# A change to a kernel

A Trainium2 kernel in raw Bass. Each change is traced through the code before it is run; then its result is given, and at the end why.

## The inputs

From the reference program:

~~~python
kernel_name = 'mk_cond_resid_d2_seqx_r2_b4e9fa'
~~~

The reference program's inputs, by name, type and shape:

~~~text
x: float32 [8, 512, 512]
cond_256: float32 [8, 128]
mask_SxS_bk1: bool [512, 512]
L0_cond_Wq: float32 [512, 512]
L0_cond_Wk: float32 [512, 512]
L0_cond_Wv: float32 [512, 512]
L0_cond_Wo: float32 [512, 512]
L0_cond_rms_scale: float32 [512]
L0_cond_Wc: float32 [1024, 128]
L0_cond_bc: float32 [1024]
L1_cond_q_right: float32 [4, 128]
L1_cond_spectral_gate: float32 [1, 1, 1, 128]
~~~

## The kernel

This version passes the check below. Parts that the changes do not touch are left out, as marked.

~~~python
from contextlib import ExitStack
import concourse.bass as bass
from concourse import mybir
ALU = mybir.AluOpType
ACT = mybir.ActivationFunctionType
AX_X = mybir.AxisListType.X
F32 = mybir.dt.float32
F32R = mybir.dt.float32r
BF16 = mybir.dt.bfloat16
U8 = mybir.dt.uint8
P = 128
B, S, E = 8, 512, 512
H, D = 16, 32
C = 128
KC = E // P
TC = S // P
HG = P // D
# ... lines 18 to 29 stand in the diff
def f32(ap):
# ... lines 31 to 54 stand in the diff
        def sem(name):
            return ctx.enter_context(nc.semaphore(name))
        x_raw = [raw[:, 0], raw[:, 1]]
        w_raw = [raw[:, 2], raw[:, 3]]
# ... lines 59 to 61 left out
        x_lo = sb("x_lo", [P, 2, KC, S], F32R)
        qk_hi = [late[:, j, :].bitcast(F32R) for j in range(4)]
        qk_lo = [late[:, 4 + j, :].bitcast(F32R) for j in range(4)]
        v_out = sb("v_out", [P, 4, E], F32)
# ... lines 66 to 73 stand in the diff
        nan_part = sb("nan_part", [P, 1], F32)
# ... lines 75 to 82 left out
        mod = sb("mod", [B, 2 * E], F32)
        quat = sb("quat", [P, 12, C], F32)
        square = sb("square", [P, 12, C], F32)
# ... lines 86 to 88 left out
        left = w_raw[0].rearrange("p k (i d) -> p k i d", i=4)
        right = w_raw[1].rearrange("p k (j d) -> p k j d", j=4)
        mod_ps = ctx.enter_context(nc.psum_tensor("mod_ps", [P, 3, 512], F32))
        loaded = sem("loaded")
# ... lines 93 to 107 left out
        v_stored = [sem(f"v_stored{i}") for i in range(4)]
# ... lines 109 to 115 stand in the diff
            def load_x(b, p):
                sp.dma_start(x_raw[p], xT[b].rearrange("(k p) t -> p k t", p=P)).then_inc(x_in[p], 16)
            def load_w(n):
                sp.dma_start(w_raw[n % 2], wT[W_ORDER[n]].rearrange("(k p) e -> p k e", p=P)).then_inc(w_in[n % 2], 16)
            for k in range(KC):
                sp.dma_start(w_raw[0][:, k], wT[W_ORDER[0]][k * P:(k + 1) * P, :]).then_inc(first_in[k], 16)
                sp.dma_start(x_raw[0][:, k], xT[0, k * P:(k + 1) * P, :]).then_inc(first_in[k], 16)
            load_w(1)
# ... lines 124 to 130 stand in the diff
            sp.dma_start(gate_b[:, :], gate.partition_broadcast(P)).then_inc(loaded, 16)
            sp.dma_start(wc[:, :], wcT).then_inc(loaded, 16)
            sp.dma_start(bc8[:, :], bc.partition_broadcast(B)).then_inc(loaded, 16)
            sp.dma_start(rms8[:, :], rms_scale.partition_broadcast(B)).then_inc(loaded, 16)
# ... lines 135 to 140 left out
            def store_qk(b, which, g):
                sp.wait_ge(qk_lo_ready, QKT * b + NG * which + g + 1)
                to = scr["qk"[which]][b * NG + g]
# ... lines 144 to 174 left out
        def _(act):
# ... lines 176 to 183 left out
            def batch(b, p, more, first=False):
# ... lines 185 to 192 left out
                for m in range(QKT):
# ... lines 194 to 196 left out
                    act.activation(qk_hi[m % 4], proj[:, m % 4, :], ACT.Copy,
                                   scale=QSCALE if m < NG else 1.0).then_inc(qk_hi_ready, 1)
# ... lines 199 to 212 left out
        def _(dve):
# ... lines 214 to 234 left out
            done = [0]
            def link(ins):
                done[0] += 1
                ins.then_inc(dve_step, 1)
# ... lines 239 to 245 stand in the diff
            link(dve.tensor_scalar(row_nan[:, :], row_nan[:, :], 0.0, None, ALU.mult))
            dve.tensor_reduce(nan_part[:, :], row_nan[:, :], AX_X, ALU.add).then_inc(nan_ready, 1)
            dve.wait_ge(sig_exp, 1)
            link(dve.tensor_scalar(c_sig[:, :], c_sig[:, :], 1.0, None, ALU.add))
            link(dve.reciprocal(c_sig[:, :], c_sig[:, :]))
            dve.tensor_tensor(c_silu[:, :], cT[:, :], c_sig[:, :], ALU.mult).then_inc(silu_ready, 1)
# ... lines 252 to 263 left out
        def _(pe):
            def passes(out, hi, lo, other_hi, other_lo, first=False):
                for k in range(KC):
# ... lines 267 to 270 left out
                    last = pe.matmul(out, lo(k), other_hi(k), start=False, stop=(k == KC - 1))
                last.then_inc(projected, 1)
            def batch(b, p, first=False):
                for c in range(VT):
# ... lines 275 to 279 left out
                    passes(proj[:, c, :], lambda k: x_hi[:, p, k, t], lambda k: x_lo[:, p, k, t],
                           lambda k: w_hi[2][:, k, :], lambda k: w_lo[2][:, k, :],
                           first=first and c == 0)
# ... lines 283 to 305 left out
        def _(pool):
            done = [0]
            def link(ins):
                done[0] += 1
                ins.then_inc(pool_step, 1)
                pool.wait_ge(pool_step, done[0])
# ... lines 312 to 343 left out
            for k in range(4):
                for j in range(4):
                    q, sign = by_right[k][j]
                    last = pool.tensor_scalar(right[:, k, j, :], quat[:, 8 + q, :], float(sign), 0.0, ALU.mult, ALU.add)
            link(last)
            for k in range(4):
                to = rot if k == 0 else term
                for j in range(4):
                    last = pool.tensor_tensor(to[:, j], left[:, k], right[:, k, j, :].unsqueeze(1).to_broadcast([P, 4, C]),
                                              ALU.mult)
                link(last)
                if k > 0:
                    link(pool.tensor_tensor(rot[:, :, :, :], rot[:, :, :, :], term[:, :, :, :], ALU.add))
# ... lines 357 to 363 stand in the diff
        def ps(name, shape):
# ... lines 365 to 382 stand in the diff
        x_s = late[:, 4:6, :]
        scaled = sb("scaled", [P, E])
        junk = sb("junk", [P, E], BF16)
# ... lines 386 to 390 left out
        tail_inv_rms = sb("tail_inv_rms", [P, TC])
# ... lines 392 to 414 stand in the diff
        scaled_ready = sem("scaled_ready")
# ... lines 416 to 437 stand in the diff
        tail_mean, tail_rstd = sem("tail_mean"), sem("tail_rstd")
        tail_shifted, tail_summed = sem("tail_shifted"), sem("tail_summed")
# ... lines 440 to 464 stand in the diff
                sp.dma_start(mod[:, b % 2], mod_scr[b].partition_broadcast(P)).then_inc(mod_in[b % 2], 16)
            def load_x(b, c):
                if TC * b + c >= 2:
                    sp.wait_ge(rotated, TC * b + c - 1)
                sp.dma_start(x_s[:, c % 2], x[b, c * P:(c + 1) * P, :]).then_inc(x_in[c % 2], 16)
# ... lines 470 to 502 stand in the diff
            for j in range(2):
                sp.wait_ge(stored[j], 16 * CHUNKS // 2)
            for c in range(TC):
# ... lines 506 to 644 stand in the diff
                    dve.wait_ge(mod_in[b % 2], 16 * (b // 2 + 1))
                dve.wait_ge(squared, m + 1)
                if m > 0:
                    dve.wait_ge(summed, m)
                dve.tensor_tensor(scaled[:, :], y_ps[:, :], mod[:, b % 2, E:], ALU.mult).then_inc(scaled_ready, 1)
            def residual(m):
                c = m % TC
                dve.wait_ge(scaled_ready, m + 1)
                dve.wait_ge(rstd_ready, m + 1)
# ... lines 654 to 694 stand in the diff
                dve.wait_ge(tail_mixed, i + 1)
                dve.tensor_tensor(tail_mix[:, 0:2, :], tail_mix[:, 0:2, :], tail_mix[:, 2:4, :],
                                  ALU.add).then_inc(tail_paired, 1)
                dve.wait_ge(tail_paired, i + 1)
# ... lines 699 to 718 stand in the diff
            for c in (2, 3):
# ... lines 720 to 738 stand in the diff
                if m > 0:
                    act.wait_ge(squared, m)
                if m >= 2:
# ... lines 742 to 776 stand in the diff
                if c == 0:
                    pool.wait_ge(mod_in[b % 2], 16 * (b // 2 + 1))
                pool.wait_ge(x_in[c % 2], 16 * (m // 2 + 1))
                pool.tensor_tensor(x_s[:, c % 2], x_s[:, c % 2], mod[:, b % 2, 0:E], ALU.add).then_inc(shifted, 1)
# ... lines 781 to 786 stand in the diff
                if m >= 2:
                    pool.wait_ge(summed, m - 1)
                pool.tensor_tensor(rstd[:, c % 2:c % 2 + 1], mean_sq[:, c % 2:c % 2 + 1], neg_half[:, :],
                                   ALU.pow).then_inc(rstd_ready, 1)
            def rotate(m):
                c = m % TC
                pool.wait_ge(summed, m + 1)
                if m >= 2:
                    pool.wait_ge(stored[c % 2], 16 * (m // 2))
                if m >= 1:
                    pool.wait_ge(rotated, m)
                rotation_products(pool, mix, x_s[:, c % 2]).then_inc(mixing, 1)
                pool.wait_ge(mixing, m + 1)
                pool.tensor_tensor(mix[:, 0:2, :], mix[:, 0:2, :], mix[:, 2:4, :], ALU.add).then_inc(paired, 1)
                pool.wait_ge(paired, m + 1)
# ... lines 802 to 811 stand in the diff
                    split(u - 1)
                if u > NG:
# ... lines 814 to 822 stand in the diff
                    pool.tensor_tensor(tail_x[c], tail_x[c], mod[:, 1, 0:E], ALU.add).then_inc(tail_shifted, 1)
                cols = slice(2 * pair, 2 * pair + 2)
                pool.wait_ge(tail_squared, 2 * pair + 2)
                pool.tensor_scalar(tail_mean_sq[:, cols], tail_sum_sq[:, cols], 1.0 / E, RMS_EPS,
                                   ALU.mult, ALU.add).then_inc(tail_mean, 1)
                pool.wait_ge(tail_mean, pair + 1)
# ... lines 829 to 842 stand in the diff
    with ExitStack() as ctx:
# ... lines 844 to 850 stand in the diff
            pass
# ... lines 852 to 860 stand in the diff
    from concourse.bass_utils import run_bass_kernel_spmd
    def laid(a):
        return np.ascontiguousarray(a)
    nc = bacc.Bacc("TRN2", target_bir_lowering=False, num_devices=1)
    x, cond = np.asarray(inputs["x"]), np.asarray(inputs["cond_256"])
    arrays = {
        "x": laid(x),
        "xT": laid(x.transpose(0, 2, 1)),
# ... lines 869 to 875 stand in the diff
        "woT": laid(np.asarray(inputs["L0_cond_Wo"]).T),
        "rms_scale": laid(inputs["L0_cond_rms_scale"]),
        "wcT": laid(np.asarray(inputs["L0_cond_Wc"]).T),
        "bc": laid(inputs["L0_cond_bc"]),
        "q_right": laid(np.asarray(inputs["L1_cond_q_right"]).reshape(-1)),
        "gate": laid(np.asarray(inputs["L1_cond_spectral_gate"]).reshape(-1)),
    }
# ... lines 883 to 889 stand in the diff
    return r.results[0]["out_0"]
~~~

## The check

Each version is built for the chip and then run in the instruction-level simulator with its race detector on. The run must end, and the outputs must be finite and agree with the reference within bounds. A version can fail by a data race, a semaphore race, a deadlock, NaN or inf, wrong values, a read of memory that it has not written, or a refusal by the build. The simulator fills memory that was never written with NaN and refuses most reads of bytes that still belong to an earlier tile.

## Change 1, to the kernel above

~~~diff
--- before.py
+++ after.py
@@ -18,12 +18,12 @@
 NG = H // HG
 U = B * NG
 TILES = TC * HG
-RB = 3
-RING, BANKS = 12, 3
-AHEAD, TURN_AFTER = 23, 18
-VALUE_AT, PROJECT_AT, SQUARE_AT = 3, 8, 15
-RESCALE_AT, SUMS_AT, VALUES_AT, RESIDUAL_AT = 5, 6, 7, 12
-PAIR_AT, TOTAL_AT = (1, 9), (12, 4)
+N = U * TILES
+RING, SLOTS = 12, HG + 1
+SCORE_AHEAD, MASK_AHEAD, EXP_AHEAD = 10, 6, 4
+VALUE_AT, SCALE_AT, PROJECT_AT = 2, 2, 3
+NORM_AT, INVERT_AT, RESCALE_AT, RESIDUAL_AT, SQUARE_AT = 4, 0, 1, 2, 0
+BURST, SKIPS = 4, (4, 9, 14)
 MASKED = 1e30
 QSCALE = -float(D) ** -0.5
 RMS_EPS, NORM_EPS = 1e-6, 1e-8
@@ -31,24 +31,21 @@
     return ap.bitcast(F32)
 class Rows:
     def __init__(self, nc, ctx, scr):
-        self.q = [ctx.enter_context(nc.sbuf_tensor(f"q_rows{i}", [P, HG, S], F32R)) for i in range(2)]
-        self.k = [ctx.enter_context(nc.sbuf_tensor(f"k_rows{i}", [P, HG, S], F32R)) for i in range(2)]
-        self.q_in = [ctx.enter_context(nc.semaphore(f"q_in{i}")) for i in range(RB)]
-        self.k_in = [ctx.enter_context(nc.semaphore(f"k_in{i}")) for i in range(RB)]
+        self.q = ctx.enter_context(nc.sbuf_tensor("q_rows", [P, 2, HG, S], F32R))
+        self.k = ctx.enter_context(nc.sbuf_tensor("k_rows", [P, 2, HG, S], F32R))
+        self.q_in = [ctx.enter_context(nc.semaphore(f"q_in{i}")) for i in range(2)]
+        self.k_in = [ctx.enter_context(nc.semaphore(f"k_in{i}")) for i in range(2)]
         self.scr = scr
-    def add_third(self, nc, ctx):
-        self.q.append(ctx.enter_context(nc.sbuf_tensor("q_rows2", [P, HG, S], F32R)))
-        self.k.append(ctx.enter_context(nc.sbuf_tensor("k_rows2", [P, HG, S], F32R)))
     def load(self, sp, u):
-        p = u % RB
-        for r in range(3):
+        p = u % 2
+        for r in range(4):
             rows = slice(r * D, (r + 1) * D)
-            sp.dma_start(f32(self.q[p][rows]),
+            sp.dma_start(f32(self.q[rows, p]),
                          self.scr["q"][u, r % 2].rearrange("(i d) t -> d i t", d=D)).then_inc(self.q_in[p], 16)
-            sp.dma_start(f32(self.k[p][rows]),
+            sp.dma_start(f32(self.k[rows, p]),
                          self.scr["k"][u, r // 2].rearrange("(i d) t -> d i t", d=D)).then_inc(self.k_in[p], 16)
-def projections(nc, xT, wT, scr, raw, rows, late, qk_stored, wo_hi, wo_lo, mask, maskT, condT, cond, wcT, bc, rms_scale,
-                q_right, gate, mod_scr, mask_bias, maskT_bias, rot, ident):
+def projections(nc, xT, wT, scr, raw, rows, late, qk_stored, wo_hi, wo_lo, mask, condT, cond, wcT, bc, rms_scale,
+                q_right, gate, mod_scr, mask_bias, rot, ident):
     with ExitStack() as ctx:
         def sb(name, shape, dt):
             return ctx.enter_context(nc.sbuf_tensor(name, shape, dt))
@@ -66,8 +63,6 @@
         proj = ctx.enter_context(nc.psum_tensor("proj", [P, 4, 512], F32))
         mask_words = sb("mask_words", [P, TC, S // 4], mybir.dt.int32)
         mask_u8 = mask_words[:, :, :].bitcast(U8)
-        maskT_words = sb("maskT_words", [P, TC, S // 4], mybir.dt.int32)
-        maskT_u8 = maskT_words[:, :, :].bitcast(U8)
         row_least = sb("row_least", [P, TC], F32)
         row_open = sb("row_open", [P, TC], F32)
         row_nan = sb("row_nan", [P, TC], F32)
@@ -109,7 +104,7 @@
         VT, QKT = TC, 2 * NG
         TASKS = VT + QKT
         W_ORDER = (2, 0, 1, 3)
-        LOADED = 16 * 9
+        LOADED = 16 * 8
         block = ctx.enter_context(nc.Block())
         @block.sync
         def _(sp):
@@ -124,7 +119,6 @@
             sp.wait_ge(first_lo, 2 * KC)
             load_w(2)
             sp.dma_start(mask_words[:, :, :], mask.rearrange("(c p) t -> p c t", p=P)).then_inc(loaded, 16)
-            sp.dma_start(maskT_words[:, :, :], maskT.rearrange("(c p) t -> p c t", p=P)).then_inc(loaded, 16)
             sp.dma_start(cT[:, :], condT).then_inc(loaded, 16)
             sp.dma_start(quat[:, 0:8, :], cond.partition_broadcast(P)).then_inc(loaded, 16)
             sp.dma_start(quat[:, 8:12, :], q_right.partition_broadcast(P)).then_inc(loaded, 16)
@@ -239,7 +233,6 @@
                 dve.wait_ge(dve_step, done[0])
             dve.wait_ge(loaded, LOADED)
             link(dve.tensor_scalar(mask_bias[:, :, :], mask_u8, MASKED, None, ALU.mult))
-            link(dve.tensor_scalar(maskT_bias[:, :, :], maskT_u8, MASKED, None, ALU.mult))
             link(dve.tensor_reduce(row_least[:, :], mask_bias[:, :, :], AX_X, ALU.min))
             link(dve.tensor_scalar(row_open[:, :], row_least[:, :], MASKED / 2, None, ALU.is_lt))
             link(dve.reciprocal(row_nan[:, :], row_open[:, :]))
@@ -357,7 +350,7 @@
             for i in range(4):
                 last = pool.tensor_scalar(rot[:, i, i, :], rot[:, i, i, :], 1.0, 1.0, ALU.mult, ALU.add)
             last.then_inc(rot_ready, 1)
-def attention(nc, x, scr, rows, late, qk_stored, mod_scr, out, mask_bias, maskT_bias, rot, ident, wo_hi, wo_lo):
+def attention(nc, x, scr, rows, late, qk_stored, mod_scr, out, mask_bias, rot, ident, wo_hi, wo_lo):
     with ExitStack() as ctx:
         def sb(name, shape, dt=F32):
             return ctx.enter_context(nc.sbuf_tensor(name, shape, dt))
@@ -365,18 +358,15 @@
             return ctx.enter_context(nc.psum_tensor(name, shape, F32))
         def sem(name):
             return ctx.enter_context(nc.semaphore(name))
-        rows.add_third(nc, ctx)
         v_sb = sb("v_sb", [P, 2, TC, E])
-        weights = sb("weights", [P, RING, S])
-        least = sb("least", [P, 2, TC, HG])
-        least_parts = sb("least_parts", [P, TC, P])
-        least_rows = sb("least_rows", [2 * HG, S])
-        pair_sum = sb("pair_sum", [P, HG, S])
-        ones = sb("ones", [P, D])
-        sums_T = sb("sums_T", [P, S // D, D])
-        inv = sb("inv", [P, S // D])
+        probs = sb("probs", [P, RING, S])
+        turned_probs = sb("turned_probs", [P, SLOTS, TC, S])
+        den = sb("den", [P, 2, HG, TC])
+        least = sb("least", [P, 2, TILES])
+        inv = sb("inv", [P, HG, TC])
+        inv_d = sb("inv_d", [P, TC, HG, D])
         inv_T = sb("inv_T", [P, S])
-        o_T = sb("o_T", [P, 2, S])
+        o_T = sb("o_T", [P, S])
         o_hi = sb("o_hi", [P, 2, NG, S], F32R)
         o_lo = sb("o_lo", [P, 2, NG, S], F32R)
         mod = sb("mod_b", [P, 2, 2 * E])
@@ -392,23 +382,20 @@
         neg_half = sb("minus_half", [P, 1])
         mix = late[:, 0:4, :]
         acc = late[:, 6:8, :]
-        row_ps = ps("row_ps", [P, 2, 512])
-        score_ps = ps("score_ps", [P, BANKS, 512])
+        score_ps = ps("score_ps", [P, 4, 512])
+        turn_ps = ps("turn_ps", [P, 2, 512])
         value_ps = ps("value_ps", [P, 512])
-        sum_ps = ps("sum_ps", [P, 512])
         y_ps = ps("y_ps", [P, 512])
         v_in = [sem(f"v_in{i}") for i in range(2)]
         mod_in = [sem(f"mod_in{i}") for i in range(2)]
         x_in = [sem(f"xc_in{i}") for i in range(2)]
         stored = [sem(f"stored{i}") for i in range(2)]
-        least_in = [sem(f"least_in{i}") for i in range(RB)]
-        consts_set, minus_set, banks_set = sem("consts_set"), sem("minus_set"), sem("banks_set")
-        row_filled, row_taken = sem("row_filled"), sem("row_taken")
-        hi_split, parts_ready = sem("hi_split"), sem("parts_ready")
-        mask_set, scored, exped = sem("mask_set"), sem("scored"), sem("exped")
-        valued, paired_up, totalled = sem("valued"), sem("paired_up"), sem("totalled")
-        sums_turned, inverted, inv_turned = sem("sums_turned"), sem("inverted"), sem("inv_turned")
-        o_scaled, o_hi_ready, o_ready = sem("o_scaled"), sem("o_hi_ready"), sem("o_ready")
+        scored, masked, exped, turned = sem("scored"), sem("masked"), sem("exped"), sem("turned")
+        out_act, out_dve = sem("out_act"), sem("out_dve")
+        inverted, spread = sem("inverted"), sem("spread")
+        scale_turned, scale_out = sem("scale_turned"), sem("scale_out")
+        valued, normed = sem("valued"), sem("normed")
+        o_hi_ready, o_ready = sem("o_hi_ready"), sem("o_ready")
         y_ready = sem("y_ready")
         squared = sem("squared")
         mean_ready, rstd_ready = sem("mean_ready"), sem("rstd_ready")
@@ -416,22 +403,34 @@
         shifted = sem("shifted")
         summed = sem("summed")
         half_set = sem("half_set")
+        passed = sem("passed")
         mixing = sem("mixing")
         paired = sem("paired")
         rotated = sem("rotated")
+        def place(n):
+            return n + (n + TILES - SCALE_AT) // TILES - 1
+        def scale_place(u):
+            return place(TILES * (u + 1) + SCALE_AT - 1) + 1
+        AT = {place(n): n for n in range(N)}
+        def by_act(n):
+            return n % 2 == 1
+        def place_free(eng, at):
+            if at in AT and by_act(AT[at]):
+                eng.wait_ge(out_act, AT[at] // 2 + 1)
+            elif at in AT:
+                eng.wait_ge(out_dve, AT[at] // 2 + 1)
+            elif at >= 0:
+                eng.wait_ge(scale_out, (at + 1) // (TILES + 1))
+        def take_waits(eng):
+            eng.sem_inc(passed, 1)
         def rotation_products(eng, to, chunk):
             return eng.tensor_tensor(to.rearrange("p j (i d) -> p j i d", i=4), rot[:, :, :, :],
                                      chunk.rearrange("p (j d) -> p j d", j=4).unsqueeze(2).to_broadcast([P, 4, 4, C]),
                                      ALU.mult)
-        def row_place(n):
-            return n + max(0, (n - TURN_AFTER - 1 + TILES) // TILES)
-        def turn_place(u):
-            return min(TILES * u + TURN_AFTER + 1, TILES * U) + u
-        tail_scaled = [weights[:, c, :] for c in range(TC)]
-        tail_out = [weights[:, TC + c, :] for c in range(TC)]
-        tail_mix = weights[:, 2 * TC:3 * TC, :]
+        tail_scaled = [turned_probs[:, 0, c, :] for c in range(TC)]
+        tail_mix = probs[:, 0:TC, :]
+        tail_out = [probs[:, TC + c, :] for c in range(TC)]
         tail_x = [v_sb[:, 0, c, :] for c in range(TC)]
-        tail_y = [row_ps[:, 0, :], row_ps[:, 1, :], score_ps[:, 0, :], score_ps[:, 1, :]]
         tail_in = [sem(f"tail_in{c}") for c in range(TC)]
         tail_stored = [sem(f"tail_stored{c}") for c in range(TC)]
         tail_squared, tail_scaled_ready = sem("tail_squared"), sem("tail_scaled_ready")
@@ -440,25 +439,19 @@
         tail_mixed, tail_paired = sem("tail_mixed"), sem("tail_paired")
         dve_rotated = sem("dve_rotated")
         BY_POOL = 1
-        ROTATED = {0: 1, 2: 2, 3: 3}
+        ROTATED = {0: 2, 2: 3, 3: 4}
         CHUNKS = TC * (B - 1)
-        ALL_VALUED = TC * U
         block = ctx.enter_context(nc.Block())
         @block.sync
         def _(sp):
             def load_unit(u):
-                if u >= RB:
-                    sp.wait_ge(scored, TILES * (u - RB + 1))
+                if u >= 2:
+                    sp.wait_ge(scored, TILES * (u - 1))
                 rows.load(sp, u)
             def load_v(b):
                 if b >= 2:
-                    sp.wait_ge(valued, TC * NG * (b - 1))
+                    sp.wait_ge(valued, NG * (b - 1))
                 sp.dma_start(v_sb[:, b % 2], scr["v"][b].rearrange("c p e -> p c e")).then_inc(v_in[b % 2], 16)
-            def load_least(u):
-                sp.wait_ge(row_taken, turn_place(u) + 1)
-                for i in range(HG):
-                    sp.dma_start(f32(rows.q[u % RB][3 * D:3 * D + 2, i, :]),
-                                 least_rows[2 * i:2 * i + 2, :]).then_inc(least_in[u % RB], 16)
             def load_mod(b):
                 if b >= 2:
                     sp.wait_ge(summed, TC * (b - 1))
@@ -470,33 +463,30 @@
             def store(b, c):
                 sp.wait_ge(rotated, TC * b + c + 1)
                 sp.dma_start(out[b, c * P:(c + 1) * P, :], acc[:, c % 2]).then_inc(stored[c % 2], 16)
+            load_v(0)
             for j in range(4):
                 sp.wait_ge(qk_stored[j], 16 * 4 * B)
-            load_v(0)
-            load_unit(2)
-            load_least(0)
             for u in range(U):
                 b, g = u // NG, u % NG
-                if u + 2 < U and u > 0:
+                if u + 2 < U:
                     load_unit(u + 2)
+                if g == 0:
+                    load_mod(b)
                 if g == 1 and b + 1 < B:
                     load_v(b + 1)
-                if g == 0:
-                    load_mod(b)
-                if u + 1 < U:
-                    load_least(u + 1)
                 if u >= NG + 2:
                     store((u - NG - 2) // NG, (u - NG - 2) % NG)
                 if u >= NG:
                     load_x(b - 1, g)
-            sp.wait_ge(valued, TC * NG * (B - 1))
+            sp.wait_ge(valued, NG * (B - 1))
             for c in range(TC):
                 sp.dma_start(tail_x[c], x[B - 1, c * P:(c + 1) * P, :]).then_inc(tail_in[c], 16)
-            for c in (TC - 2, TC - 1):
-                store(B - 2, c)
+            store(B - 2, TC - 2)
+            sp.wait_ge(dve_rotated, 1)
+            sp.dma_start(out[B - 2, (TC - 1) * P:TC * P, :], acc[:, 1]).then_inc(stored[1], 16)
             for c in (0, 2, BY_POOL, 3):
                 if c == BY_POOL:
-                    sp.wait_ge(rotated, CHUNKS + 1)
+                    sp.wait_ge(rotated, CHUNKS)
                 else:
                     sp.wait_ge(dve_rotated, ROTATED[c])
                 sp.dma_start(out[B - 1, c * P:(c + 1) * P, :], tail_out[c]).then_inc(tail_stored[c], 16)
@@ -506,139 +496,103 @@
                 sp.wait_ge(tail_stored[c], 16)
         @block.tensor
         def _(pe):
-            def row_scores(n):
-                u, c, i = n // TILES, n % TILES // HG, n % HG
+            def score(n):
+                u, i, c = n // TILES, n % TILES // TC, n % TC
                 if n % TILES == 0:
-                    pe.wait_ge(rows.q_in[u % RB], 48 * (u // RB + 1))
-                    pe.wait_ge(rows.k_in[u % RB], 48 * (u // RB + 1))
-                if row_place(n) >= 2:
-                    pe.wait_ge(row_taken, row_place(n) - 1)
-                pe.matmul(row_ps[:, row_place(n) % 2, :], rows.q[u % RB][0:3 * D, i, c * P:(c + 1) * P],
-                          rows.k[u % RB][0:3 * D, i, :], start=True, stop=True).then_inc(row_filled, 1)
-            def turn_least(u):
-                pe.wait_ge(parts_ready, u + 1)
-                pe.wait_ge(row_taken, turn_place(u) - 1)
+                    pe.wait_ge(rows.q_in[u % 2], 64 * (u // 2 + 1))
+                    pe.wait_ge(rows.k_in[u % 2], 64 * (u // 2 + 1))
+                if n >= 4:
+                    pe.wait_ge(masked, n - 3)
+                pe.matmul(score_ps[:, n % 4, :], rows.q[:, u % 2, i, c * P:(c + 1) * P], rows.k[:, u % 2, i, :],
+                          start=True, stop=True).then_inc(scored, 1)
+            def turn(n):
+                pe.wait_ge(exped, n + 1)
+                place_free(pe, place(n) - 2)
+                for j in range(TC):
+                    last = pe.transpose(turn_ps[:, place(n) % 2, j * P:(j + 1) * P], probs[:, n % RING, j * P:(j + 1) * P],
+                                        ident[:, :])
+                last.then_inc(turned, 1)
+            def turn_scale(u):
+                pe.wait_ge(spread, u + 1)
+                place_free(pe, scale_place(u) - 2)
                 for c in range(TC):
-                    last = pe.transpose(row_ps[:, turn_place(u) % 2, c * P:(c + 1) * P], least_parts[:, c, :], ident[:, :])
-                last.then_inc(row_filled, 1)
-            def score(u, t):
-                j, i = t // HG, t % HG
-                if t == 0:
-                    pe.wait_ge(least_in[u % RB], 64 * (u // RB + 1))
-                    pe.wait_ge(minus_set, RB)
-                pe.wait_ge(mask_set, TILES * u + t + 1)
-                pe.matmul(score_ps[:, (TILES * u + t) % BANKS, :], rows.k[u % RB][0:3 * D + 2, i, j * P:(j + 1) * P],
-                          rows.q[u % RB][0:3 * D + 2, i, :], start=False, stop=True,
-                          skip_group_check=True).then_inc(scored, 1)
-            def value(u, j):
+                    last = pe.transpose(turn_ps[:, scale_place(u) % 2, c * P:(c + 1) * P],
+                                        inv_d[:, c].rearrange("p i d -> p (i d)"), ident[:, :])
+                last.then_inc(scale_turned, 1)
+            def values(u):
                 b, g = u // NG, u % NG
-                if g == 0 and j == 0:
+                if g == 0:
                     pe.wait_ge(v_in[b % 2], 16 * (b // 2 + 1))
-                pe.wait_ge(exped, TILES * u + HG * (j + 1))
-                if j == 0 and u > 0:
-                    pe.wait_ge(o_scaled, u)
-                for i in range(HG):
-                    h = HG * g + i
-                    last = pe.matmul(value_ps[i * D:(i + 1) * D, :], v_sb[:, b % 2, j, h * D:(h + 1) * D],
-                                     weights[:, (TILES * u + HG * j + i) % RING, :], start=(j == 0), stop=(j == TC - 1))
+                pe.wait_ge(out_act, TILES // 2 * (u + 1))
+                pe.wait_ge(out_dve, TILES // 2 * (u + 1))
+                if u > 0:
+                    pe.wait_ge(normed, u)
+                for j in range(TC):
+                    for i in range(HG):
+                        h = HG * g + i
+                        last = pe.matmul(value_ps[i * D:(i + 1) * D, :], v_sb[:, b % 2, j, h * D:(h + 1) * D],
+                                         turned_probs[:, (HG * u + i) % SLOTS, j, :], start=(j == 0), stop=(j == TC - 1))
                 last.then_inc(valued, 1)
-            def total(u, half):
-                pe.wait_ge(paired_up, 2 * u + half + 1)
-                if half == 0 and u > 0:
-                    pe.wait_ge(sums_turned, u)
-                for i in range(HG):
-                    last = pe.matmul(sum_ps[i * D:(i + 1) * D, :], ones[:, :], pair_sum[:, i, :],
-                                     start=(half == 0), stop=(half == 1))
-                last.then_inc(totalled, 1)
-            def project(m, part, to=None):
+            def project(m, part, y):
                 b, c = m // TC, m % TC
                 k, way = part // 3, part % 3
-                if part % 3 == 0:
+                if way == 0:
                     pe.wait_ge(o_ready, NG * b + k + 1)
-                if part == 0 and to is None and m > 0:
+                if part == 0 and 0 < m < CHUNKS:
                     pe.wait_ge(scaled_ready, m)
                 t = slice(c * P, (c + 1) * P)
                 left = o_lo if way == 2 else o_hi
                 right = wo_lo if way == 1 else wo_hi
-                last = pe.matmul(y_ps[:, :] if to is None else to, left[:, b % 2, k, t], right[:, k, :], start=(part == 0), stop=(part == 11))
+                last = pe.matmul(y, left[:, b % 2, k, t], right[:, k, :], start=(part == 0), stop=(part == 11))
                 if part == 11:
                     last.then_inc(y_ready, 1)
-            for k in range(BANKS):
-                last = pe.matmul(score_ps[:, k, :], wo_hi[:, 0, 0:P], wo_hi[:, 0, :], start=True, stop=True)
-            last.then_inc(banks_set, 1)
-            pe.wait_ge(consts_set, 2)
-            for n in range(AHEAD):
-                row_scores(n)
-                if n == TURN_AFTER:
-                    turn_least(0)
-            for u in range(U):
-                for t in range(TILES):
-                    n = TILES * u + t + AHEAD
-                    if n < TILES * U:
-                        row_scores(n)
-                    if n % TILES == TURN_AFTER % TILES and u + 1 < U:
-                        turn_least(u + 1)
-                    score(u, t)
-                    if t % HG == VALUE_AT and TILES * u + t >= HG + VALUE_AT:
-                        done = TILES * u + t - HG - VALUE_AT
-                        value(done // TILES, done % TILES // HG)
-                    if t == TOTAL_AT[1] and u > 0:
-                        total(u - 1, 1)
-                    if t == TOTAL_AT[0]:
-                        total(u, 0)
-                    if u >= NG and PROJECT_AT <= t < PROJECT_AT + 6:
-                        for part in (2 * (t - PROJECT_AT), 2 * (t - PROJECT_AT) + 1):
-                            project(u - NG, part)
-            value(U - 1, TC - 1)
-            total(U - 1, 1)
-            pe.wait_ge(exped, TILES * U)
-            for c in range(TC):
-                for part in range(12):
-                    project(CHUNKS + c, part, tail_y[c])
+            for n in range(SCORE_AHEAD):
+                score(n)
+            for n in range(N):
+                u, t = n // TILES, n % TILES
+                if t == VALUE_AT and u > 0:
+                    values(u - 1)
+                    turn_scale(u - 1)
+                if n + SCORE_AHEAD < N:
+                    score(n + SCORE_AHEAD)
+                if u >= NG and 0 <= t - PROJECT_AT < 12:
+                    project(u - NG, t - PROJECT_AT, y_ps[:, :])
+                turn(n)
+            values(U - 1)
+            turn_scale(U - 1)
+            for parts in (range(9), range(9, 12)):
+                for c in range(TC):
+                    for part in parts:
+                        project(CHUNKS + c, part, score_ps[:, c, :])
         @block.vector
         def _(dve):
-            def row_least(n):
-                u, c, i = n // TILES, n % TILES // HG, n % HG
-                dve.wait_ge(row_filled, row_place(n) + 1)
-                if n % TILES == 0 and u >= 2:
-                    dve.wait_ge(parts_ready, u - 1)
-                bank = row_ps[:, row_place(n) % 2, :]
-                dve.tensor_tensor_reduce(bank, bank, mask_bias[:, c, :], 1.0, 3e38, ALU.add, ALU.min,
-                                         least[:, u % 2, c, i:i + 1]).then_inc(row_taken, 1)
-            def split_least(u):
-                dve.wait_ge(row_taken, row_place(TILES * u + TILES - 1) + 1)
+            def mask(n):
+                c = n % TC
+                dve.wait_ge(scored, n + 1)
+                if n >= RING:
+                    dve.wait_ge(turned, n - RING + 1)
+                take_waits(dve)
+                dve.tensor_tensor_reduce(probs[:, n % RING, :], score_ps[:, n % 4, :], mask_bias[:, c, :], 1.0, 3e38,
+                                         ALU.add, ALU.min,
+                                         least[:, n // TILES % 2, n % TILES:n % TILES + 1]).then_inc(masked, 1)
+            def invert(u):
+                dve.wait_ge(exped, TILES * (u + 1))
                 if u > 0:
-                    dve.wait_ge(row_filled, turn_place(u - 1) + 1)
-                dve.tensor_copy(least_parts[:, :, 0:2 * HG:2].bitcast(F32R), least[:, u % 2]).then_inc(hi_split, 1)
-                dve.wait_ge(hi_split, u + 1)
-                dve.tensor_tensor(least_parts[:, :, 1:2 * HG:2].bitcast(F32R), least[:, u % 2],
-                                  least_parts[:, :, 0:2 * HG:2], ALU.subtract).then_inc(parts_ready, 1)
-            def take_rows(u):
-                dve.wait_ge(row_filled, turn_place(u) + 1)
+                    dve.wait_ge(spread, u)
+                dve.reciprocal(inv[:, :, :], den[:, u % 2]).then_inc(inverted, 1)
+            def move_out(n):
+                h = n // TC
+                dve.wait_ge(turned, n + 1)
+                if h >= SLOTS:
+                    dve.wait_ge(valued, (h - SLOTS) // HG + 1)
+                dve.tensor_copy(turned_probs[:, h % SLOTS, :, n % TC * P:(n % TC + 1) * P],
+                                turn_ps[:, place(n) % 2, :].rearrange("p (j t) -> p j t", j=TC)).then_inc(out_dve, 1)
+            def norm(u):
+                dve.wait_ge(valued, u + 1)
+                dve.wait_ge(scale_out, u + 1)
                 if u > 0:
-                    dve.wait_ge(least_in[(u - 1) % RB], 64 * ((u - 1) // RB + 1))
-                dve.tensor_copy(least_rows[:, :], row_ps[0:2 * HG, turn_place(u) % 2, :]).then_inc(row_taken, 1)
-            def turn_sums(u):
-                dve.wait_ge(totalled, 2 * (u + 1))
-                dve.transpose(sums_T[:, :, :].rearrange("p n d -> p (n d)"), sum_ps[:, :]).then_inc(sums_turned, 1)
-                dve.wait_ge(sums_turned, u + 1)
-                dve.reciprocal(inv[:, :], sums_T[:, :, 0]).then_inc(inverted, 1)
-            def pair_up(n):
-                dve.wait_ge(exped, 2 * HG * (n + 1))
-                if n > 0:
-                    dve.wait_ge(totalled, n)
-                first, second = 2 * HG * n % RING, (2 * HG * n + HG) % RING
-                dve.tensor_tensor(pair_sum[:, :, :], weights[:, first:first + HG, :], weights[:, second:second + HG, :],
-                                  ALU.add).then_inc(paired_up, 1)
-            def scale_values(u):
-                dve.wait_ge(valued, TC * (u + 1))
-                dve.wait_ge(inverted, u + 1)
-                dve.transpose(inv_T[:, :].rearrange("p (n d) -> p n d", d=D),
-                              inv[:, :].unsqueeze(2).to_broadcast([P, S // D, D])).then_inc(inv_turned, 1)
-                dve.wait_ge(inv_turned, u + 1)
-                if u >= 2:
-                    dve.wait_ge(o_ready, u - 1)
-                dve.tensor_tensor(o_T[:, u % 2], value_ps[:, :], inv_T[:, :], ALU.mult).then_inc(o_scaled, 1)
+                    dve.wait_ge(o_ready, u)
+                dve.tensor_tensor(o_T[:, :], value_ps[:, :], inv_T[:, :], ALU.mult).then_inc(normed, 1)
             def rescale(m):
                 b = m // TC
                 if m % TC == 0:
@@ -654,41 +608,32 @@
                 dve.wait_ge(shifted, m + 1)
                 dve.scalar_tensor_tensor(x_s[:, c % 2], scaled[:, :], rstd[:, c % 2:c % 2 + 1], x_s[:, c % 2],
                                          ALU.mult, ALU.add).then_inc(summed, 1)
-            dve.memset(ones[:, :], 1.0).then_inc(consts_set, 1)
-            dve.memset(least_parts[:, :, :], 0.0).then_inc(consts_set, 1)
-            dve.wait_ge(consts_set, 2)
-            for n in range(AHEAD):
-                row_least(n)
-                if n == TILES - 1:
-                    split_least(0)
-                if n == TURN_AFTER:
-                    take_rows(0)
-            for u in range(U):
-                for t in range(TILES):
-                    n = TILES * u + t + AHEAD
-                    if n < TILES * U:
-                        row_least(n)
-                    if n % TILES == TILES - 1 and u + 1 < U:
-                        split_least(n // TILES)
-                    if n % TILES == TURN_AFTER % TILES and u + 1 < U:
-                        take_rows(u + 1)
-                    if t in PAIR_AT and TILES * u + t > TILES // 2:
-                        pair_up(2 * u + PAIR_AT.index(t) - 1)
-                    if t == RESCALE_AT and u > NG:
-                        rescale(u - NG - 1)
-                    if t == SUMS_AT and u > 0:
-                        turn_sums(u - 1)
-                    if t == VALUES_AT and u > 0:
-                        scale_values(u - 1)
-                    if t == RESIDUAL_AT and u > NG:
-                        residual(u - NG - 1)
-            pair_up(2 * U - 1)
+            done = 0
+            for n in range(MASK_AHEAD):
+                mask(n)
+            done = MASK_AHEAD
+            for n in range(N):
+                u, t = n // TILES, n % TILES
+                if t == INVERT_AT and u > 0:
+                    invert(u - 1)
+                for _ in range(BURST if t == VALUE_AT else 0 if t in SKIPS else 1):
+                    if done < N:
+                        mask(done)
+                    done += 1
+                if t == RESCALE_AT and u > NG:
+                    rescale(u - NG - 1)
+                if t == RESIDUAL_AT and u > NG:
+                    residual(u - NG - 1)
+                if t == NORM_AT and u > 0:
+                    norm(u - 1)
+                if not by_act(n - 1) and n > 0:
+                    move_out(n - 1)
+            invert(U - 1)
             rescale(CHUNKS - 1)
-            turn_sums(U - 1)
-            scale_values(U - 1)
             residual(CHUNKS - 1)
+            norm(U - 1)
             def rotate(i, chunk, to):
-                dve.wait_ge(valued, ALL_VALUED)
+                dve.wait_ge(turned, N)
                 if i > 0:
                     dve.wait_ge(dve_rotated, i)
                 rotation_products(dve, tail_mix, chunk).then_inc(tail_mixed, 1)
@@ -699,20 +644,24 @@
                 dve.tensor_tensor(to, tail_mix[:, 0, :], tail_mix[:, 1, :], ALU.add).then_inc(dve_rotated, 1)
             def tail_rescale(c):
                 dve.wait_ge(tail_squared, c + 1)
-                dve.tensor_tensor(tail_scaled[c], tail_y[c], mod[:, 1, E:], ALU.mult).then_inc(tail_scaled_ready, 1)
+                dve.tensor_tensor(tail_scaled[c], score_ps[:, c, :], mod[:, 1, E:], ALU.mult).then_inc(tail_scaled_ready, 1)
             def tail_residual(c):
                 dve.wait_ge(tail_rstd, c // 2 + 1)
                 dve.wait_ge(tail_shifted, c + 1)
                 dve.scalar_tensor_tensor(tail_x[c], tail_scaled[c], tail_inv_rms[:, c:c + 1], tail_x[c],
                                          ALU.mult, ALU.add).then_inc(tail_summed, 1)
+            dve.wait_ge(summed, CHUNKS)
+            dve.wait_ge(stored[1], 16 * (CHUNKS // 2 - 1))
+            rotate(0, x_s[:, 1], acc[:, 1])
             dve.wait_ge(mod_in[1], 16 * (B // 2))
+            dve.wait_ge(valued, U)
             for c in (0, 1):
                 tail_rescale(c)
             dve.wait_ge(tail_scaled_ready, 2)
             for c in (1, 0):
                 tail_residual(c)
             dve.wait_ge(tail_summed, 2)
-            rotate(0, tail_x[0], tail_out[0])
+            rotate(1, tail_x[0], tail_out[0])
             for c in (2, 3):
                 tail_rescale(c)
             dve.wait_ge(tail_scaled_ready, 4)
@@ -720,19 +669,30 @@
                 tail_residual(c)
             dve.wait_ge(tail_summed, 4)
             for c in (2, 3):
-                rotate(c - 1, tail_x[c], tail_out[c])
+                rotate(c, tail_x[c], tail_out[c])
         @block.scalar
         def _(act):
-            def set_mask(n):
-                if n >= BANKS:
-                    act.wait_ge(exped, n - BANKS + 1)
-                act.activation(score_ps[:, n % BANKS, :], maskT_bias[:, n % TILES // HG, :], ACT.Copy).then_inc(mask_set, 1)
             def exp(n):
-                act.wait_ge(scored, n + 1)
-                if n >= RING:
-                    act.wait_ge(valued, (n - RING) // HG + 1)
-                    act.wait_ge(paired_up, (n - RING) // (2 * HG) + 1)
-                act.activation(weights[:, n % RING, :], score_ps[:, n % BANKS, :], ACT.Exp, scale=-1.0).then_inc(exped, 1)
+                u, i, c = n // TILES, n % TILES // TC, n % TC
+                act.wait_ge(masked, n + 1)
+                if n % TILES == 0 and u >= 2:
+                    act.wait_ge(inverted, u - 1)
+                act.activation(probs[:, n % RING, :], probs[:, n % RING, :], ACT.Exp,
+                               bias=least[:, u % 2, n % TILES:n % TILES + 1], scale=-1.0,
+                               accum_out=den[:, u % 2, i, c:c + 1]).then_inc(exped, 1)
+            def move_out(n):
+                h = n // TC
+                act.wait_ge(turned, n + 1)
+                if h >= SLOTS:
+                    act.wait_ge(valued, (h - SLOTS) // HG + 1)
+                act.activation(turned_probs[:, h % SLOTS, :, n % TC * P:(n % TC + 1) * P],
+                               turn_ps[:, place(n) % 2, :].rearrange("p (j t) -> p j t", j=TC),
+                               ACT.Copy).then_inc(out_act, 1)
+            def move_scale(u):
+                act.wait_ge(scale_turned, u + 1)
+                if u > 0:
+                    act.wait_ge(normed, u)
+                act.activation(inv_T[:, :], turn_ps[:, scale_place(u) % 2, :], ACT.Copy).then_inc(scale_out, 1)
             def square(m):
                 c = m % TC
                 act.wait_ge(y_ready, m + 1)
@@ -742,35 +702,49 @@
                     act.wait_ge(mean_ready, m - 1)
                 act.activation(junk[:, :], y_ps[:, :], ACT.Square,
                                accum_out=sum_sq[:, c % 2:c % 2 + 1]).then_inc(squared, 1)
-            act.wait_ge(banks_set, 1)
-            for n in range(BANKS):
-                set_mask(n)
-            for u in range(U):
-                for t in range(TILES):
-                    n = TILES * u + t
-                    exp(n)
-                    if n >= 1 and n + BANKS - 1 < TILES * U:
-                        set_mask(n + BANKS - 1)
-                    if t == SQUARE_AT and u >= NG:
-                        square(u - NG)
+            for n in range(EXP_AHEAD):
+                exp(n)
+            done = EXP_AHEAD
+            for n in range(N):
+                u, t = n // TILES, n % TILES
+                for _ in range(BURST if t == VALUE_AT else 0 if t in SKIPS else 1):
+                    if done < N:
+                        exp(done)
+                    done += 1
+                if t == SQUARE_AT and u > NG:
+                    square(u - NG - 1)
+                if t == SCALE_AT and u > 0:
+                    move_scale(u - 1)
+                if by_act(n - 1) and n > 0:
+                    move_out(n - 1)
+            move_out(N - 1)
+            square(CHUNKS - 1)
+            move_scale(U - 1)
             for c in range(TC):
                 act.wait_ge(y_ready, CHUNKS + c + 1)
                 if c == 0:
                     act.wait_ge(squared, CHUNKS)
                 else:
                     act.wait_ge(tail_squared, c)
-                act.activation(junk[:, :], tail_y[c], ACT.Square,
+                act.activation(junk[:, :], score_ps[:, c, :], ACT.Square,
                                accum_out=tail_sum_sq[:, c:c + 1]).then_inc(tail_squared, 1)
         @block.gpsimd
         def _(pool):
+            def spread_inverse(u):
+                pool.wait_ge(inverted, u + 1)
+                if u > 0:
+                    pool.wait_ge(scale_turned, u)
+                pool.tensor_copy(inv_d[:, :, :, :], inv[:, :, :].rearrange("p i c -> p c i").unsqueeze(3)
+                                 .to_broadcast([P, TC, HG, D])).then_inc(spread, 1)
             def split(u):
                 b, g = u // NG, u % NG
                 if g == 0 and b >= 2:
                     pool.wait_ge(y_ready, TC * (b - 1))
-                pool.wait_ge(o_scaled, u + 1)
-                pool.tensor_copy(o_hi[:, b % 2, g, :], o_T[:, u % 2]).then_inc(o_hi_ready, 1)
+                pool.wait_ge(normed, u + 1)
+                take_waits(pool)
+                pool.tensor_copy(o_hi[:, b % 2, g, :], o_T[:, :]).then_inc(o_hi_ready, 1)
                 pool.wait_ge(o_hi_ready, u + 1)
-                pool.tensor_tensor(o_lo[:, b % 2, g, :], o_T[:, u % 2], f32(o_hi[:, b % 2, g, :]),
+                pool.tensor_tensor(o_lo[:, b % 2, g, :], o_T[:, :], f32(o_hi[:, b % 2, g, :]),
                                    ALU.subtract).then_inc(o_ready, 1)
             def shift(m):
                 b, c = m // TC, m % TC
@@ -781,6 +755,7 @@
             def rms(m):
                 c = m % TC
                 pool.wait_ge(squared, m + 1)
+                take_waits(pool)
                 pool.tensor_scalar(mean_sq[:, c % 2:c % 2 + 1], sum_sq[:, c % 2:c % 2 + 1], 1.0 / E, RMS_EPS,
                                    ALU.mult, ALU.add).then_inc(mean_ready, 1)
                 pool.wait_ge(mean_ready, m + 1)
@@ -802,10 +777,9 @@
                 pool.tensor_tensor(acc[:, c % 2], mix[:, 0, :], mix[:, 1, :], ALU.add).then_inc(rotated, 1)
             pool.memset(neg_half[:, :], -0.5).then_inc(half_set, 1)
             pool.wait_ge(half_set, 1)
-            for i in range(RB):
-                pool.memset(f32(rows.k[i][3 * D:3 * D + 2, :, :]), -1.0).then_inc(minus_set, 1)
-                pool.wait_ge(minus_set, i + 1)
             for u in range(U):
+                if u > 0:
+                    spread_inverse(u - 1)
                 if u > NG:
                     rms(u - NG - 1)
                 if u > 0:
@@ -814,9 +788,9 @@
                     rotate(u - NG - 1)
                 if u >= NG:
                     shift(u - NG)
+            spread_inverse(U - 1)
             rms(CHUNKS - 1)
             split(U - 1)
-            rotate(CHUNKS - 1)
             for pair in range(2):
                 for c in (2 * pair, 2 * pair + 1):
                     pool.wait_ge(tail_in[c], 16)
@@ -829,14 +803,14 @@
                 pool.tensor_tensor(tail_inv_rms[:, cols], tail_mean_sq[:, cols],
                                    neg_half[:, :].to_broadcast([P, 2]), ALU.pow).then_inc(tail_rstd, 1)
             pool.wait_ge(tail_summed, 1)
-            pool.wait_ge(rotated, CHUNKS)
+            pool.wait_ge(rotated, CHUNKS - 1)
             rotation_products(pool, mix, tail_x[BY_POOL]).then_inc(mixing, 1)
-            pool.wait_ge(mixing, CHUNKS + 1)
+            pool.wait_ge(mixing, CHUNKS)
             pool.tensor_tensor(mix[:, 0:2, :], mix[:, 0:2, :], mix[:, 2:4, :], ALU.add).then_inc(paired, 1)
-            pool.wait_ge(paired, CHUNKS + 1)
-            pool.wait_ge(valued, ALL_VALUED)
+            pool.wait_ge(paired, CHUNKS)
+            pool.wait_ge(turned, N)
             pool.tensor_tensor(tail_out[BY_POOL], mix[:, 0, :], mix[:, 1, :], ALU.add).then_inc(rotated, 1)
-def program(nc, x, xT, cond, condT, mask, maskT, wT, rms_scale, wcT, bc, q_right, gate, out):
+def program(nc, x, xT, cond, condT, mask, wT, rms_scale, wcT, bc, q_right, gate, out):
     scr = {n: nc.dram_tensor(f"{n}_scratch", (B * NG, 2, P, S), F32, kind="Internal").ap() for n in "qk"}
     scr["v"] = nc.dram_tensor("v_scratch", (B, TC, P, E), F32, kind="Internal").ap()
     mod_scr = nc.dram_tensor("mod_scratch", (B, 2 * E), F32, kind="Internal").ap()
@@ -844,7 +818,6 @@
         wo_hi = ctx.enter_context(nc.sbuf_tensor("wo_hi", [P, KC, E], F32R))
         wo_lo = ctx.enter_context(nc.sbuf_tensor("wo_lo", [P, KC, E], F32R))
         mask_bias = ctx.enter_context(nc.sbuf_tensor("mask_bias", [P, TC, S], BF16))
-        maskT_bias = ctx.enter_context(nc.sbuf_tensor("maskT_bias", [P, TC, S], BF16))
         rot = ctx.enter_context(nc.sbuf_tensor("rot", [P, 4, 4, C], F32))
         ident = ctx.enter_context(nc.sbuf_tensor("ident", [P, P], F32))
         with nc.sbuf_tensor("raw", [P, 4, KC, S], F32) as raw:
@@ -852,9 +825,9 @@
         rows = Rows(nc, ctx, scr)
         late = ctx.enter_context(nc.sbuf_tensor("late", [P, 8, 512], F32))
         qk_stored = [ctx.enter_context(nc.semaphore(f"qk_stored{i}")) for i in range(4)]
-        projections(nc, xT, wT, scr, raw, rows, late, qk_stored, wo_hi, wo_lo, mask, maskT, condT, cond, wcT, bc,
-                    rms_scale, q_right, gate, mod_scr, mask_bias, maskT_bias, rot, ident)
-        attention(nc, x, scr, rows, late, qk_stored, mod_scr, out, mask_bias, maskT_bias, rot, ident, wo_hi, wo_lo)
+        projections(nc, xT, wT, scr, raw, rows, late, qk_stored, wo_hi, wo_lo, mask, condT, cond, wcT, bc, rms_scale,
+                    q_right, gate, mod_scr, mask_bias, rot, ident)
+        attention(nc, x, scr, rows, late, qk_stored, mod_scr, out, mask_bias, rot, ident, wo_hi, wo_lo)
 def kernel(**inputs):
     import numpy as np
     import concourse.bacc as bacc
@@ -869,7 +842,6 @@
         "cond": laid(cond.reshape(-1)),
         "condT": laid(cond.T),
         "mask": laid(np.asarray(inputs["mask_SxS_bk1"]).view(np.int32)),
-        "maskT": laid(laid(np.asarray(inputs["mask_SxS_bk1"]).T).view(np.int32)),
         "wqT": laid(np.asarray(inputs["L0_cond_Wq"]).T),
         "wkT": laid(np.asarray(inputs["L0_cond_Wk"]).T),
         "wvT": laid(np.asarray(inputs["L0_cond_Wv"]).T),
@@ -883,7 +855,7 @@
     dram = {n: nc.dram_tensor(f"in_{n}", a.shape, mybir.dt.from_np(a.dtype), kind="ExternalInput").ap()
             for n, a in arrays.items()}
     out = nc.dram_tensor("out_0", (B, S, E), F32, kind="ExternalOutput").ap()
-    program(nc, dram["x"], dram["xT"], dram["cond"], dram["condT"], dram["mask"], dram["maskT"],
+    program(nc, dram["x"], dram["xT"], dram["cond"], dram["condT"], dram["mask"],
             [dram["wqT"], dram["wkT"], dram["wvT"], dram["woT"]], dram["rms_scale"], dram["wcT"], dram["bc"],
             dram["q_right"], dram["gate"], out)
     r = run_bass_kernel_spmd(nc, [{f"in_{n}": a for n, a in arrays.items()}], core_ids=[0])
~~~

### Trace

1. The diff, in order.
- Constants: N = U * TILES, RING 12, SLOTS 5, new lead and slot numbers.
- `Rows`: q and k hold two units, four 32-row groups, counts of 64.
- `projections`: maskT buffers, load and conversion go; LOADED becomes 16 * 8.
- Attention memory: `probs`, `turned_probs`, `den`, `least`, `inv`, `inv_d`, single `o_T`; PSUM `score_ps` (4 banks), `turn_ps` (2).
- Semaphores `masked`, `turned`, `out_act`, `out_dve`, `spread`, `scale_turned`, `scale_out`, `normed`, `passed`; helpers `place`, `scale_place`, `AT`, `place_free`.
- SP: unit, v, tail stores. PE: score, turn, turn_scale, values, project. DVE: mask, invert, move_out, norm, tail. ACT: exp, move_out, move_scale, square. Pool: spread_inverse, split, last rotation.
- Signatures and host arrays drop maskT.

2. Constants: TC = 4, HG = 4, NG = 4, so TILES = 16, U = 32, N = 512, CHUNKS = 28. LOADED falls by one DMA, the maskT load, and exactly one such line is removed. The count agrees.

3. Does it fit? PSUM: 4 + 2 + 1 + 1 = 8 banks, the whole of it. SBUF in bytes per partition: wo 16384, mask_bias 4096, rot 8192, ident 512, rows 32768, late 16384, v_sb 16384, probs 24576, turned_probs 40960, inv_d 2048, inv_T 2048, o_T 2048, o_hi and o_lo 32768, mod_b 8192, scaled 2048, junk 1024, den 128, least 128, inv 64. The sum is 210752. The page "SBUF — State Buffer" of the Trainium skill gives about 208 KiB usable. The remainder is about 2,100 bytes, and the names in that block are statistics columns of a few bytes; the allocations on lines 386 to 390 are left out.

4. Rows. Four r values, each `then_inc(self.q_in[p], 16)`, give 64 per unit, and `score` waits `64 * (u // 2 + 1)`. Unit 2 reuses slot 0 after `scored` >= 16, unit 31 after 480. Matmul reads all 128 partitions, all loaded. Closed.

5. Score and probs rings. score(4) waits `masked` >= 1, and mask(0) is the reader of bank 0. mask(12) waits `turned` >= 1, the reader of slot 0. Middle trip: mask(200) waits `turned` >= 189. Last: mask(511) waits 500. `least` half 0 is rewritten by mask(32), which has `turned` >= 21, so exps 0 to 15 are done. `den` half 0 at exp(32) waits `inverted` >= 1. These close.

6. The leads. At n = 0 DVE issues mask(6), at n = 1 mask(7) and move_out(0), at n = 2 masks 8 to 11. ACT at n = 2 issues exps 6 to 9, then move_out(1). PE scores 0 to 9 are ahead, and score(10) and score(11) are issued at n = 0 and n = 1 with `masked` >= 7 and 8; mask(11) therefore needs score(11), issued before turn(1). No cycle at the start.

7. Turn banks at the start. `place(n)` = n + (n + 14) // 16 - 1. place(0) = -1 (bank 1), place(1) = 0, place(2) = 2, place(3) = 3 (bank 1). turn(3) calls place_free at 1, which is not in AT, so the wait is `scale_out` >= 2 // 17 = 0. Does anything keep turn(3) off move_out(0)'s read of bank 1? turn(2) waited `out_act` >= 1, from move_out(1) on ACT, behind exp(9), which waited `masked` >= 10. mask(9) stands behind move_out(0) on DVE, whose queue the page "PSUM — Partial Sum Buffer" of the Trainium skill calls strict FIFO. The order exists through that chain.

8. Turn banks in the middle. scale_place(0) = place(17) + 1 = 18; place(18) = 19. turn_scale(0) calls place_free at 16, where AT[16] = 16, an even tile, so `out_dve` >= 9; move_out(16) is the ninth on DVE. Place 20 (n = 19) looks at 18, so `scale_out` >= 19 // 17 = 1. move_scale(0) supplies it. Correct in mid-run.

9. Turn banks at the end. The PE lines right after the loop over n are `values(U - 1)` and `turn_scale(U - 1)`. scale_place(31) = place(16 * 32 + 1) + 1 = place(513) + 1. place(513) = 513 + 527 // 16 - 1 = 513 + 32 - 1 = 544, so the scale place is 545 and place_free gets 543.

10. Is 543 a key of AT? `AT = {place(n): n for n in range(N)}` ends at n = 511, and place(511) = 511 + 525 // 16 - 1 = 511 + 32 - 1 = 542. Place 543 would be tile 512, which does not exist. The third branch is therefore taken: `eng.wait_ge(scale_out, (at + 1) // (TILES + 1))` = 544 // 17 = 32, since 17 * 32 = 544.

11. Can `scale_out` reach 32 there? Its only increment is in `move_scale(u)`, one for each u. Those for u = 0 to 30 give 31. The 32nd is `move_scale(U - 1)`, whose first line is `act.wait_ge(scale_turned, u + 1)`, that is 32. `scale_turned` gets its 32nd increment from the last transpose of turn_scale(31), which stands behind the PE wait of step 10. PE waits for ACT and ACT waits for PE. Nothing else increments either semaphore, so the cycle closes on every schedule. DVE's `norm(31)` also waits on `scale_out` >= 32, and the last projections never issue.

12. Remaining places. values(u) waits both out counts at 8(u+1) and `normed`; the head slots use `valued` with 5 slots: head 5 waits `valued` >= 1, head 0 being in unit 0. `inv` rewrites wait `spread`, `inv_d` waits `scale_turned`, `inv_T` waits `normed`, `o_T` waits `o_ready`. `passed` has increments from DVE and Pool but no wait, so no wait can be met by different increments. Moving `load_v(0)` ahead of the `qk_stored` waits touches v scratch; its stores' waits are in left-out lines of `projections`, where v_out and `v_stored` end their scope.

13. Tail counts: `rotated` reaches 27 in the loop (u = 5 to 31), Pool waits CHUNKS - 1 = 27 and SP waits 28 for BY_POOL; `dve_rotated` runs 1 to 4 and ROTATED matches. They agree but lie beyond the stop.

14. Weighing. No race or illegal operand was found earlier, and the cycle of step 11 is certain. The forecast is that the run proceeds through all 512 tiles and then stops, with PE waiting for `scale_out` 32 and ACT for `scale_turned` 32.

Verdict before the run: it deadlocks (chance of passing: 4 in 100).

### Result

The version deadlocked.

~~~text
DeadlockException: Deadlock detected!
simulate(): machine quiescent with 40 timeline(s) still parked — deadlock:
  core 0 I-10846: parked on SemWait { wait: SyncWait { sync_type: semaphore, id: 157, ant_name: Some("scale_out"), wait_mode: sem_ge_imm, wait_value: Some(32), wait_reg: None }, receive_overhead_ns: 11 }
  core 0 I-12919: parked on SemWait { wait: SyncWait { sync_type: semaphore, id: 156, ant_name: Some("scale_turned"), wait_mode: sem_ge_imm, wait_value: Some(32), wait_reg: None }, receive_overhead_ns: 4 }
  core 0 I-13636: parked on SemWait { wait: SyncWait { sync_type: semaphore, id: 159, ant_name: Some("normed"), wait_mode: sem_ge_imm, wait_value: Some(32), wait_reg: None }, receive_overhead_ns: 8 }
  core 0 I-2111: parked on SemWait { wait: SyncWait { sync_type: semaphore, id: 190, ant_name: Some("dve_rotated"), wait_mode: sem_ge_imm, wait_value: Some(1), wait_reg: None }, receive_overhead_ns: 0 }
  core 0 I-7560: parked on SemWait { wait: SyncWait { sync_type: semaphore, id: 157, ant_name: Some("scale_out"), wait_mode: sem_ge_imm, wait_value: Some(32), wait_reg: None }, receive_overhead_ns: 29 }
[cut]
~~~

## Trying a fix

Steps 9 to 11 hold: I-7560 fits PE at `scale_out` 32, I-12919 ACT at `scale_turned` 32; I-10846 and I-13636 fit `norm(31)` and `split(31)`. The list is cut. `scale_place` must give the last turn the next real place, 543, on bank 1, so `place_free` examines tile 510.

~~~diff
--- before.py
+++ after.py
@@ -411,5 +411,5 @@
             return n + (n + TILES - SCALE_AT) // TILES - 1
         def scale_place(u):
-            return place(TILES * (u + 1) + SCALE_AT - 1) + 1
+            return min(place(TILES * (u + 1) + SCALE_AT - 1), place(N - 1)) + 1
         AT = {place(n): n for n in range(N)}
         def by_act(n):
~~~

Only unit 31 changes: min(544, 542) + 1 = 543. `place_free(541)` then waits `out_dve` >= 256, which `values(31)` has already awaited. Both `turn_scale` and `move_scale` stay on bank 1, and unit 30 keeps 528. No memory or count is added. The risk is a race or wrong value in the tail, which never ran; its printed counts of 27, 28 and 1 to 4 agree, so passing is likely. Chance of passing: 89 in 100.

The patched version passed the check.

The pass confirms that the clamp breaks the cycle and that the tail counts agree; the patched version was not run on a chip. It cures the fault and gives up nothing: `values(31)` has already awaited `out_dve` >= 256, so no order is added. The forecast's "the tail, which never ran" is too wide: SP, parked at `dve_rotated` 1, was already past issuing the `tail_x` loads.

## Why change 1 failed

A wait whose only remaining increment stands behind itself never ends; the rule comes from the code's semaphore counts. Before the change, `turn_place` clamped its result with `min(..., TILES * U)`, so the last extra turn took the place right after the last tile: `turn_place(31)` is 543 and `row_place(511)` is 542. The new `scale_place` dropped that clamp and gave 545, so `place_free` looked up 543, which no tile holds, and fell to the `scale_out` branch. A chip would hang too, by the same semaphore arithmetic (not run).

The trace in hindsight. Steps 9 to 11 decided it, and their numbers recount correctly. The bank order of steps 7 and 8 and the tail counts of step 13 fit the patched version's pass, which also answers the space doubt left by step 3's sum of 210752 bytes for that build. Step 13's "beyond the stop" is too wide: `rotated` had reached 27 before the stop, since SP passed the wait in `store(B - 2, TC - 2)` before it parked at `dve_rotated` 1. Step 3's remaining columns and step 12's remark on `v_stored` rested on left-out lines; the patch does not touch either.

To carry over. When a closed formula places extra items between loop items in a shared ring of banks, evaluate it for the last unit, where the following items do not exist, and check that the resulting wait does not ask for the completion of the item itself or of one that must follow it.
